# A change to a kernel

A Trainium2 kernel in raw Bass. Each change is traced through the code before it is run; then its result is given, and at the end why.

## The kernel

This version passes the check below. Parts that the changes do not touch are left out, as marked.

~~~python
from contextlib import ExitStack
import concourse.bass as bass
from concourse import mybir
F32 = mybir.dt.float32
F32R = mybir.dt.float32r
I32 = mybir.dt.int32
ALU = mybir.AluOpType
ACT = mybir.ActivationFunctionType
AX = mybir.AxisListType
P = 128
N = 192
CH = 128
# ... lines 13 to 15 left out
NBLK = N // BLOCK_A
# ... lines 17 to 25 left out
NCHUNK = 2 * FF // P
CAPACITY = -(-TOKENS * 5 // (4 * EXPERTS))
EPS5 = 1e-5
# ... lines 29 to 32 left out
def need(eng, sem, value):
    if isinstance(value, int) and value <= 0:
        return
    eng.wait_ge(sem, value)
class Chain:
    def __init__(self, eng, sem):
        self.eng, self.sem, self.count = eng, sem, 0
# ... lines 40 to 43 left out
def load_tiles(eng, dst, src, n, sem, tiles=(0, TPB)):
    lo, hi = tiles
# ... lines 46 to 56 left out
LN_STEPS = 17
def ln_step(nc, dve, step, stepped, before, stats, work, channels, mulv, addv, rstd, shift, plus=0.0):
# ... lines 59 to 64 left out
        ins = v.tensor_tensor(work[:, 0:2, :].rearrange("p k w -> p w k"), stats[:, :, 1:3], stats[:, :, 4:6], ALU.add)
    elif step == 1:
        ins = v.tensor_tensor(diff, stats[:, :, 1], stats[:, :, 4], ALU.subtract)
    elif step == 2:
        ins = v.scalar_tensor_tensor(sq, diff, 0.25 * mulv, diff, ALU.mult, ALU.mult)
    elif step == 3:
        ins = v.scalar_tensor_tensor(var, m2, mulv / channels, sq, ALU.mult, ALU.add)
    elif step == 4:
        ins = v.tensor_scalar(var, var, addv, None, ALU.add)
    elif step == 5:
        ins = v.tensor_scalar(t.bitcast(I32), var.bitcast(I32), 1, None, ALU.arith_shift_right)
    elif step == 6:
        ins = v.tensor_scalar(y.bitcast(I32), t.bitcast(I32), -1.0, float(RSQRT_MAGIC), ALU.mult, ALU.add)
# ... lines 78 to 85 left out
        ins = v.scalar_tensor_tensor(shift, mean2, -0.5, y, ALU.mult, ALU.mult)
# ... lines 87 to 92 left out
    lo, hi = kinds[0], kinds[-1] + 1
# ... lines 94 to 100 left out
        ins = v.tensor_tensor(work[:, 0:2, lo:hi, :].rearrange("p q k w -> p (k w) q"), of[:, :, 1:3], of[:, :, 4:6], ALU.add)
    elif step == 1:
        ins = v.tensor_tensor(diff, of[:, :, 1], of[:, :, 4], ALU.subtract)
    elif step == 2:
        ins = v.scalar_tensor_tensor(sq, diff, 0.25, diff, ALU.mult, ALU.mult)
# ... lines 106 to 109 left out
        ins = v.tensor_scalar(var, var, EPS5, None, ALU.add)
    elif step == 5:
        ins = v.tensor_scalar(t.bitcast(I32), var.bitcast(I32), 1, None, ALU.arith_shift_right)
    elif step == 6:
        ins = v.tensor_scalar(y.bitcast(I32), t.bitcast(I32), -1.0, float(RSQRT_MAGIC), ALU.mult, ALU.add)
# ... lines 115 to 122 left out
        ins = v.scalar_tensor_tensor(shift, mean2, -0.5, y, ALU.mult, ALU.mult)
    ins.then_inc(stepped, 1)
def setup_parts(nc, d, s, ctx, ps):
    sb = lambda name, shape, dt=F32: ctx.enter_context(nc.sbuf_tensor(name, shape, dt))
    sem = lambda name: ctx.enter_context(nc.semaphore(name))
# ... lines 128 to 137 left out
    loaded, ident_made, const_made = sem("setup_loaded"), sem("ident_made"), sem("const_made")
# ... lines 139 to 202 left out
        ident = s["ident"]
# ... lines 204 to 213 left out
PASSES = (("x", 3, 2), ("pp", 1, 4), ("lp", 1, 4), ("ip", 1, 4))
GROUPS_A = []
for _s, (_name, _k, _size) in enumerate(PASSES):
# ... lines 217 to 221 left out
STATS_A = [[] for _ in range(NG_A)]
COEFS_A = [[] for _ in range(NG_A)]
# ... lines 224 to 229 left out
PAIR_OF = ((1, 1), (0, 0), (0, 1), (1, 0))
PAIR_STEPS = LN_STEPS + 2
LP_EARLY = 14
FIRST_LP = [[] for _ in range(NG_A)]
# ... lines 234 to 244 left out
    lo, hi = kinds[0], kinds[-1] + 1
# ... lines 246 to 252 left out
        ins = v.tensor_tensor(work[:, 0:2, lo:hi, :].rearrange("p q k w -> p (k w) q"), of[:, :, 1:3], of[:, :, 4:6], ALU.add)
    elif step == 1:
        ins = v.tensor_tensor(diff, of[:, :, 1], of[:, :, 4], ALU.subtract)
    elif step == 2:
        ins = v.scalar_tensor_tensor(sq, diff, 0.25, diff, ALU.mult, ALU.mult)
    elif step == 3:
        ins = v.scalar_tensor_tensor(var, m2, 1.0 / CH, sq, ALU.mult, ALU.add)
# ... lines 260 to 266 left out
        ins = v.tensor_scalar(t.bitcast(I32), var.bitcast(I32), 1, None, ALU.arith_shift_right)
    elif step == 6:
        ins = v.tensor_scalar(y.bitcast(I32), t.bitcast(I32), -1.0, float(RSQRT_MAGIC), ALU.mult, ALU.add)
# ... lines 270 to 277 left out
        ins = v.scalar_tensor_tensor(shift, mean2, -0.5, y, ALU.mult, ALU.mult)
# ... lines 279 to 289 left out
def operand_loads(bufs, d, name, g, a_lo, a_hi):
    lo, hi = CC * a_lo, CC * a_hi
    view = lambda name, rows, g: d[name][rows, bass.ds(g, 1), lo:hi].rearrange("b o c -> b (o c)")
    to = lambda rows=slice(0, P), shift=0: bufs[name][rows, lo + shift:hi + shift]
    low, high, first, second = slice(0, P), slice(P, N), slice(0, 64), slice(64, P)
# ... lines 295 to 303 left out
def project_phase(nc, d, s):
    with ExitStack() as ctx:
        sb = lambda name, shape, dt=F32: ctx.enter_context(nc.sbuf_tensor(name, shape, dt))
        sem = lambda name: ctx.enter_context(nc.semaphore(name))
# ... lines 308 to 310 left out
        work = sb("work_a", [P, 6, 2, TPB])
        pair_coefs = [sb(f"coefs_{name}", [P, 2, 2, TPB]) for name in ("pl", "ix")]
        stats = [pair_stats[pair][:, k] for pair, k in PAIR_OF]
        coef = [pair_coefs[pair][:, :, k, :] for pair, k in PAIR_OF]
# ... lines 315 to 320 left out
        psT = ctx.enter_context(nc.psum_tensor("psT_a", [P, 2, 512], F32))
        psZ = ctx.enter_context(nc.psum_tensor("psZ_a", [P, 3, 2, 512], F32))
        loaded = [[sem(f"loaded_{name}_{k}") for k in range(len(CHUNKS))] for name, _, _ in PASSES]
        statted = [sem(f"statted_{name}") for name, _, _ in PASSES]
# ... lines 325 to 327 left out
        turned, copied, projected = sem("turned"), sem("copied"), sem("projected")
# ... lines 329 to 348 left out
        def _(sp):
# ... lines 350 to 387 left out
        def norm(wait, engine_op, sem_out, n, G, which, last):
            if ahead(G, 3, last) is None:
                return
            count, (i, g, t0, size) = ahead(G, 3, last)
            if g == 0:
                wait(coefs_ready, coefs_of(n + count // NG_A, i))
            for t in which(i, t0, size):
                ins = engine_op(tiles_in[i][:, t, :], coef[i][:, 0, t:t + 1], coef[i][:, 1, t:t + 1])
            ins.then_inc(sem_out, 1)
        @block.scalar
        def _(act):
            def op(x, r, b):
                return nc.scalar.activation(x, x, ACT.Identity, bias=b, scale=r)
            def copy_turned(n, count, grp):
                i, g, t0, size = grp
                act.wait_ge(turned, NG_A * n + count + 1)
                need(act, projected, NG_A * n + count - 1)
                nc.scalar.copy(xT[:, count % 2, 0:size * P], psT[:, count % 2, 0:size * P]).then_inc(copied, 1)
            def body(n, last):
                for G, (i, g, t0, size) in enumerate(GROUPS_A):
                    norm(act.wait_ge, op, normed_act, n, G, act_tiles, last)
                    nxt = ahead(G, 1, last)
# ... lines 410 to 426 left out
        def _(pool):
            def op(x, r, b):
                return nc.gpsimd.tensor_scalar(x, x, r, b, ALU.mult, ALU.add)
            def wait(sem, value):
                wait_by_event(pool, sem, value, pool_passed)
            def times_ab3(n, g):
                pool.wait_ge(multiplied, NG_A * n + AT_IP + g + 1)
                tiles = slice(4 * g, 4 * g + 4)
# ... lines 435 to 457 left out
        def _(pe):
# ... lines 459 to 462 left out
            def turn(n, count, grp):
                i, g, t0, size = grp
                pe.wait_ge(normed_act, NG_A * n + count + 1)
                pe.wait_ge(normed_pool, NG_A * n + count + 1)
                need(pe, copied, NG_A * n + count - 1)
                for j in range(size):
                    ins = nc.tensor.transpose(psT[:, count % 2, j * P:j * P + P], tiles_in[i][:, t0 + j, :], s["ident"][:])
                ins.then_inc(turned, 1)
            def body(n, last):
                for G, (i, g, t0, size) in enumerate(GROUPS_A):
                    nxt = ahead(G, 1, last)
# ... lines 474 to 485 left out
        def _(dve):
# ... lines 487 to 489 left out
            def stats_of(n, i, t):
                for k in range(len(CHUNKS)):
                    if t == CHUNKS[k][0]:
                        dve.wait_ge(loaded[i][k], 16 * CHUNK_DMAS[k] * (n + 1))
                ins = v.bn_stats(stats[i][:, t, :], tiles_in[i][:, t, :])
                if t == TPB - 1:
                    ins.then_inc(statted[i], 1)
            def coef_step(n, pair, step, kinds=(0, 1)):
                nonlocal chains
                if step == 0:
                    for k in kinds:
                        i = PAIR_OF.index((pair, k))
                        dve.wait_ge(statted[i], n + 1 + (i == 0))
                if step < PAIR_STEPS - 1:
                    pair_step(nc, dve, step, own, LN_STEPS * chains, pair_stats[pair], work, kinds, scales[pair], pair_coefs[pair],
                              coefs_ready)
                else:
                    chains += 1
                    if pair == PAIR_IX and 1 in kinds:
                        dve.wait_ge(coefs_ready, coefs_of(n + 1, 0))
                        v.tensor_copy(s["coef_x"][:, :, TPB * (n + 1):TPB * (n + 2)], coef[0])
            def body(n, last):
                for G, (i, g, t0, size) in enumerate(GROUPS_A):
                    coefs, tiles = COEFS_A[G], STATS_A[G]
                    if n == 0:
                        tiles = FIRST_LP[G] + [entry for entry in tiles if entry[0:2] != (2, 0)]
# ... lines 516 to 570 left out
def triangle_phase(nc, d, s):
    with ExitStack() as ctx:
        sb = lambda name, shape, dt=F32: ctx.enter_context(nc.sbuf_tensor(name, shape, dt))
        sem = lambda name: ctx.enter_context(nc.semaphore(name))
# ... lines 575 to 583 left out
        psT = ctx.enter_context(nc.psum_tensor("psT_b", [P, 2, 2, 512], F32))
        psO = ctx.enter_context(nc.psum_tensor("psO_b", [P, 4, 512], F32))
        loaded = s["operands_loaded"]
        turned, copied, summed, taken = sem("turned_b"), sem("copied_b"), sem("summed_b"), sem("taken_b")
# ... lines 588 to 590 left out
        def place(Q):
            g, q = divmod(Q, PAIR)
            return g, g % 2, q
# ... lines 594 to 602 left out
        def _(sp):
# ... lines 604 to 613 left out
        def _(pe):
            ident = s["ident"]
            def turn(Q):
                g, par, q = place(Q)
                if q == 0:
                    pe.wait_ge(loaded[par], 16 * N_LOADS * (g // 2 + 2 - par))
                need(pe, copied, Q - 1)
                wide, high = psT[:, Q % 2, 0, 0:2 * N], psT[:, Q % 2, 1, 0:2 * N]
                ends = lambda ap: ap.rearrange("p (e j) -> p e j", e=2)[:, :, P:N]
                for half, a in ((wide, 0), (high, P)):
                    for e in range(2):
                        nc.tensor.transpose(half[:, N * e:N * e + P], row(par, "ab1_low", a, 2 * q + e), ident[:])
                    ins = nc.tensor.transpose(ends(half), row(par, "ab1_high", a, 2 * q), ident[:])
                ins.then_inc(turned, 1)
            turn(0)
            for C in range(HID):
# ... lines 630 to 637 left out
                steps = [(sta[:, Q % 2, e, :], mov[:, Q % 2, e, :]) for sta, mov in ((ab1T, pp_now), (lp_now, ab2_now), (sta_now, mov_now))]
# ... lines 639 to 649 left out
        def _(act):
# ... lines 651 to 657 left out
        def _(pool):
# ... lines 659 to 663 left out
        def _(dve):
# ... lines 665 to 669 left out
            def add(tiles, part):
# ... lines 671 to 680 left out
CHUNK_OF = [k for k, (lo, hi) in enumerate(CHUNKS) for _ in range(lo, hi)]
def mix_phase(nc, d, s):
    with ExitStack() as ctx:
        sb = lambda name, shape, dt=F32: ctx.enter_context(nc.sbuf_tensor(name, shape, dt))
        sem = lambda name: ctx.enter_context(nc.semaphore(name))
        x_in, xh = mix_buffers(s)
# ... lines 687 to 692 left out
        stats = sb("stats_c", [P, 2, KINDS_C, TPB, 6])
        stats_t, stats_x = stats[:, :, TRI_KIND], stats[:, :, X2_KIND]
        work = sb("work_c", [P, 6, KINDS_C, TPB])
        psT = ctx.enter_context(nc.psum_tensor("psT_c", [P, 2, 512], F32))
# ... lines 697 to 702 left out
        tri_normed_pool, turned, copied, projected, gated, tri_projected = (
# ... lines 704 to 706 left out
        stepped, shifted_t, coefst_ready, coefs2_ready = (
# ... lines 708 to 711 left out
        def all_pairs(slot, tail=0):
# ... lines 713 to 718 left out
        def there(m, par):
            return not isinstance(m, int) or 0 <= 2 * m + par < NBLK
# ... lines 721 to 734 left out
        def _(sp):
            def slot(m, par, j):
                n = 2 * m + par
                for k, (lo, hi) in enumerate(CHUNKS):
                    if j == hi // 2 - 1:
                        sp.wait_ge(x2_made, PAIRS * n + hi // 2)
                        sp.dma_start(d["s_x2"][bass.ds(n, 1), :, lo * CH:hi * CH].rearrange("o p c -> (o p) c"),
                                     x2[:, par, lo:hi, :].rearrange("p t c -> p (t c)")).then_inc(stored[par][k], 16)
                        if there(m + 1, par):
                            load_tiles(sp, x_in[:, par], d["x"], n + 2, loaded_x[par][k], (lo, hi))
            all_pairs(slot)
            for par in range(2):
                for k in range(len(CHUNKS)):
                    sp.wait_ge(stored[par][k], 16 * NBLK // 2)
        def norm_x(wait, op, sem_out, m, par, j, which):
# ... lines 750 to 755 left out
            if not isinstance(m, int) or PAIRS * n + j > 3:
                wait(turned, PAIRS * n + j - 3)
            op(xh[:, j % 4, which, :], x_in[:, par, t, :], coef_x[:, par, 0, t:t + 1], coef_x[:, par, 1, t:t + 1]
               ).then_inc(sem_out, 1)
        def norm_tri(wait, op, sem_out, m, par, j, which):
# ... lines 761 to 763 left out
            if not isinstance(m, int) or PAIRS * n + j > 3:
                wait(turned, PAIRS * n + j - 3)
# ... lines 766 to 768 left out
        def _(act):
            def op(out, x, r, b):
                return nc.scalar.activation(out, x, ACT.Identity, bias=b, scale=r)
            def copy_turned(m, par, j):
                c = PAIRS * (2 * m + par) + j
                act.wait_ge(turned, c + 1)
                need(act, tri_projected, c - 1)
                nc.scalar.copy(xT[:, j % 2, :], psT[:, j % 2, 0:3 * P]).then_inc(copied, 1)
            def slot(m, par, j):
                c = PAIRS * (2 * m + par) + j
                three, one = after(m, par, j, 3), after(m, par, j, 1)
                if three:
                    norm_x(act.wait_ge, op, normed_act, *three, 0)
                    norm_tri(act.wait_ge, op, tri_normed_act, *three, 0)
                if one:
                    copy_turned(*one)
                act.wait_ge(projected, c + 1)
                need(act, y_made, c - 1)
                nc.scalar.activation(gate[:, j % 2], psZ[:, j % 2, 0:2 * CH].rearrange("p (t c) -> p t c", t=2),
                                     ACT.Sigmoid).then_inc(gated, 1)
# ... lines 789 to 794 left out
        def _(pool):
            def op(out, x, r, b):
                return nc.gpsimd.tensor_scalar(out, x, r, b, ALU.mult, ALU.add)
            def wait(sem, value):
                wait_by_event(pool, sem, value, pool_passed)
            def slot(m, par, j):
                n = 2 * m + par
                three = after(m, par, j, 3)
                if three:
                    norm_x(wait, op, normed_pool, *three, 1)
                    norm_tri(wait, op, tri_normed_pool, *three, 1)
                k = CHUNK_OF[2 * j]
                pool.wait_ge(y_made, PAIRS * n + j + 1)
                if 2 * j == CHUNKS[k][0]:
                    need(pool, stored[par][k], 16 * m)
                if not isinstance(m, int) or m > 0:
                    pool.wait_ge(routed, PAIRS * (n - 2) + j + 1)
                nc.gpsimd.tensor_tensor(x2[:, par, 2 * j:2 * j + 2, :], y[:, j % 2], x_in[:, par, 2 * j:2 * j + 2, :],
                                        ALU.add).then_inc(x2_made, 1)
# ... lines 814 to 818 left out
        def _(pe):
            w_end = s["w_all"][:, 6 * HID:6 * HID + CH]
            def turn(m, par, j):
                c = PAIRS * (2 * m + par) + j
                pe.wait_ge(normed_act, c + 1)
                pe.wait_ge(normed_pool, c + 1)
                need(pe, copied, c - 1)
                for i in range(2):
                    nc.tensor.transpose(psT[:, j % 2, i * P:i * P + P], xh[:, j % 4, i, :], s["ident"][:])
                pe.wait_ge(tri_normed_act, c + 1)
                pe.wait_ge(tri_normed_pool, c + 1)
                nc.tensor.transpose(psT[:, j % 2, 2 * P:3 * P], tri_n[:, j % 4].rearrange("p t c -> p (t c)"), s["ident"][:]
                                    ).then_inc(turned, 1)
            def slot(m, par, j):
                n = 2 * m + par
                c = PAIRS * n + j
                if there(m, par):
                    one = after(m, par, j, 1)
                    if one:
                        turn(*one)
                    pe.wait_ge(copied, c + 1)
# ... lines 840 to 865 left out
        def _(dve):
# ... lines 867 to 877 left out
            def coef_step(m, par, step):
                n = 2 * m + par
                before = LN_STEPS * n
                tri_there, x2_there = there(m, par), there(m - 1, par)
                now = coefs[:, par]
                if step < LN_STEPS:
                    if step == 0:
                        if tri_there:
                            dve.wait_ge(statted_t, n + 1)
                        if x2_there:
                            dve.wait_ge(statted_x, n - 1)
                            need(dve, routed, PAIRS * (n - 3) + 2)
                    ln_pair_step(nc, dve, step, stepped, before, stats[:, par], work, (HID if tri_there else 0, CH if x2_there else 0), now)
                elif step == LN_STEPS:
                    dve.wait_ge(stepped, before + LN_STEPS)
                    if tri_there:
                        v.tensor_scalar(now[:, 1, TRI_KIND, :], now[:, 1, TRI_KIND, :], 1.0, None, ALU.add).then_inc(shifted_t, 1)
                    if x2_there:
                        v.tensor_copy(s["coef_2"][:, :, bass.ds(TPB * (n - 2), TPB)], coef_2[:, par]).then_inc(coefs2_ready, 1)
                elif tri_there:
                    dve.wait_ge(shifted_t, n + 1)
                    zm = s["mask"][:, bass.ds(TPB * n, TPB)].unsqueeze(1).broadcast_to([P, 2, TPB])
                    v.tensor_tensor(coef_t[:, par], coef_t[:, par], zm, ALU.mult).then_inc(coefst_ready, 1)
# ... lines 901 to 907 left out
            def slot(m, par, j):
                n = 2 * m + par
                now, ahead, behind = there(m, par), there(*next_block(m, par)), there(*last_block(m, par))
                first, per = (6, 7) if isinstance(m, int) and (m, par) == (0, 0) else (1, 3)
# ... lines 912 to 937 left out
def load_x2(eng, d, s, n, k):
    lo, hi = CHUNKS[k]
    eng.dma_start(s["x2"][:, lo:hi, :].rearrange("p t c -> p (t c)"),
                  d["s_x2"][bass.ds(n, 1), :, lo * CH:hi * CH].rearrange("o p c -> (o p) c")).then_inc(s["x2_loaded"][k], 16)
def norm_x2(nc, s, n, g, i):
    t = 4 * g + i
    r, b = (s["coef_2"][:, q, bass.ds(TPB * n + t, 1)] for q in range(2))
    ins = nc.vector.tensor_scalar(s["xh_d"][:, g % 2, i, :], s["x2"][:, t, :], r, b, ALU.mult, ALU.add)
    if i == 3:
        ins.then_inc(s["normed_d"], 1)
def route_phase(nc, d, s):
    with ExitStack() as ctx:
        sb = lambda name, shape, dt=F32: ctx.enter_context(nc.sbuf_tensor(name, shape, dt))
        sem = lambda name: ctx.enter_context(nc.semaphore(name))
# ... lines 952 to 964 left out
        b2_row, b1_rows = sb("b2_row", [1, CH]), sb("b1_rows", [NCHUNK, P])
        ps = ctx.enter_context(nc.psum_tensor("ps_route", [P, 4, 512], F32))
        loaded, below_made, own, own_a = sem("route_loaded"), sem("below_made"), sem("dve_own_r"), sem("act_exp")
        summed_shift, mean_made, turned, mean_kept, logits = (
# ... lines 969 to 977 left out
        def _(pool):
# ... lines 979 to 983 left out
        def _(sp):
            sp.dma_start(wr[:], d["Wr"]).then_inc(loaded, 16)
            sp.dma_start(br[:], d["br"].rearrange("(o e) -> o e", o=1)).then_inc(loaded, 16)
            for k in range(len(CHUNKS)):
                load_x2(sp, d, s, 0, k)
            for k in ("gamma", "beta"):
                sp.dma_start(s[k][:], d[k].rearrange("(o c) -> o c", o=1).broadcast_to([P, CH])).then_inc(affine_loaded, 16)
            sp.wait_ge(chosen_made, 1)
            for k in range(2):
                e = sp.value_load(chosen[0:1, k:k + 1], min_val=0, max_val=E - 1)
                at = bass.ds(e, 1)
                half = slice(k * FF // P, (k + 1) * FF // P)
                sp.dma_start(s["w1"][:, k * FF:(k + 1) * FF], d["W1e"][at].rearrange("o c f -> (o c) f")).then_inc(experts_loaded, 16)
                sp.dma_start(w2_raw[:, half, :], d["W2e"][at].rearrange("o (c p) d -> p (o c) d", p=P)).then_inc(experts_loaded, 16)
                sp.dma_start(b1_rows[half, :], d["b1e"][at].rearrange("o (c p) -> (o c) p", p=P)).then_inc(experts_loaded, 16)
                sp.dma_start(b2_raw[0:1, k, :], d["b2e"][at]).then_inc(experts_loaded, 16)
# ... lines 1000 to 1002 left out
        def _(pe):
# ... lines 1004 to 1007 left out
            nc.tensor.matmul(ps[:, 0, 0:1], mean[:], ones[:, 0:1], start=False, stop=True).then_inc(turned, 1)
            pe.wait_ge(mean_kept, 1)
            pe.wait_ge(loaded, 32)
# ... lines 1011 to 1015 left out
            nc.tensor.transpose(ps[:, 0, 0:NCHUNK], b1_rows[:], s["ident"][0:NCHUNK, 0:NCHUNK]).then_inc(b1_turned, 1)
# ... lines 1017 to 1019 left out
        def _(act):
            act.wait_ge(max_made, 1)
            nc.scalar.activation(vec[:, 0], ps[0:1, 1, 0:E], ACT.Exp, bias=scal[:, 0:1], accum_out=scal[:, 1:2]).then_inc(own_a, 1)
            act.wait_ge(probs_ready, 1)
            nc.scalar.activation(vec[:, 3], vec[:, 2], ACT.Exp, bias=scal[:, 3:4], accum_out=scal[:, 4:5]).then_inc(own_a, 1)
# ... lines 1025 to 1027 left out
        def _(dve):
# ... lines 1029 to 1032 left out
            dve.wait_ge(s["routed"], PAIRS * NBLK)
            v.tensor_copy(mean[:], s["psR"][:, 0:CH]).then_inc(mean_made, 1)
            dve.wait_ge(turned, 1)
# ... lines 1036 to 1051 left out
            L(v.tensor_tensor(sq[:, 0], sq[:, 0], sq[:, 1], ALU.add))
# ... lines 1053 to 1064 left out
            L(v.reduce_sum(val[:], pick_v[:], AX.X))
            v.tensor_tensor(scal[:, 5:6], val[:, 1:2], val[:, 0:1], ALU.subtract).then_inc(gap_made, 1)
            dve.wait_ge(own_a, 3)
            L(v.tensor_scalar(scal[:, 9:10], scal[:, 6:7], 1.0, None, ALU.add))
            L(v.reciprocal(w_pair[:, 0:1], scal[:, 9:10]))
            v.tensor_tensor(w_pair[:, 1:2], scal[:, 6:7], w_pair[:, 0:1], ALU.mult).then_inc(weights_made, 1)
            dve.wait_ge(s["x2_loaded"][0], 16)
            for g in range(2):
                for k in range(4):
                    norm_x2(nc, s, 0, g, k)
            dve.wait_ge(weights_spread, 1)
            L(v.tensor_copy(w_col[:], ps[:, 2, 0:2]))
            dve.wait_ge(experts_loaded, 8 * 16)
            L(v.tensor_scalar(b2_raw[:, 1, :], b2_raw[:, 1, :], w_col[0:1, 1:2], None, ALU.mult))
            v.scalar_tensor_tensor(b2_row[:], b2_raw[:, 0, :], w_col[0:1, 0:1], b2_raw[:, 1, :], ALU.mult, ALU.add).then_inc(b2_made, 1)
            for k in range(2):
                half = slice(k * FF // P, (k + 1) * FF // P)
                v.tensor_scalar(s["w2"][:, half, :], w2_raw[:, half, :], w_col[:, k:k + 1], None, ALU.mult)
            L(v.tensor_copy(s["w1_high"][:], s["w1"][:]))
            v.tensor_tensor(s["w1_low"][:], s["w1"][:], s["w1_high"][:].bitcast(F32), ALU.subtract)
            dve.wait_ge(b2_spread, 1)
            v.tensor_copy(s["b2"][:], ps[:, 3, 0:CH])
# ... lines 1087 to 1093 stand in the diff
        sem = lambda name: ctx.enter_context(nc.semaphore(name))
# ... lines 1095 to 1101 stand in the diff
        psT = ctx.enter_context(nc.psum_tensor("psT_d", [P, 2, 512], F32))
        psH = ctx.enter_context(nc.psum_tensor("psH_d", [P, NCHUNK, 512], F32))
        psY = ctx.enter_context(nc.psum_tensor("psY_d", [P, 2, 512], F32))
# ... lines 1105 to 1143 stand in the diff
                else:
# ... lines 1145 to 1342 stand in the diff
    d = dict(x=grid(x), lp=grid(l_pair), pp=grid(protein_pair), ip=grid(inter_pair), zm=z_mask.rearrange("o a b -> (o a) b"),
             ln_g=ln_g, ln_b=ln_b, lnc_g=lnc_g, lnc_b=lnc_b, Wg1=Wg1, bg1=bg1, Wg2=Wg2, bg2=bg2, Wg3=Wg3, bg3=bg3,
             W1=W1, b1=b1, W2=W2, b2=b2, W3=W3, b3=b3, Wend=Wend, bend=bend, Wsum=Wsum, bsum=bsum,
             Wr=Wr, br=br, W1e=W1e, b1e=b1e, W2e=W2e, b2e=b2e, gamma=gamma, beta=beta, out=grid(out))
    scratch = lambda name, shape: nc.dram_tensor(name, shape, F32, kind="Internal").ap()
    d["s_ab"] = scratch("scratch_ab", (N, 2 * NCG, N * CC))
    d["s_pp"] = scratch("scratch_pp", (N, NCG, N * CC))
    d["s_lp"] = scratch("scratch_lp", (N, NCG, N * CC))
    d["s_x2"] = scratch("scratch_x2", (NBLK, P, TPB * CH))
    with ExitStack() as ctx:
        s = {}
        for name, shape in (("ident", [P, P]), ("ones", [P, P]), ("w_all", [P, 6 * HID + CH]), ("ws2", [P, 2 * CH]),
                            ("mask", [P, NBLK * TPB]), ("coef_x", [P, 2, NBLK * TPB]), ("coef_2", [P, 2, NBLK * TPB]),
                            ("w1", [P, 2 * FF]), ("w2", [P, NCHUNK, CH]), ("b1", [P, NCHUNK]), ("b2", [P, CH]),
                            ("gamma", [P, CH]), ("beta", [P, CH])):
            s[name] = ctx.enter_context(nc.sbuf_tensor(name, shape, F32))
        for name in ("w1_high", "w1_low"):
            s[name] = ctx.enter_context(nc.sbuf_tensor(name, [P, 2 * FF], F32R))
        s["x2_loaded"] = [ctx.enter_context(nc.semaphore(f"loaded_d_{k}")) for k in range(len(CHUNKS))]
        s["normed_d"], s["routed"] = (ctx.enter_context(nc.semaphore(k)) for k in ("normed_d", "routed"))
        chunk_sems = lambda name: [ctx.enter_context(nc.semaphore(f"{name}_{k}")) for k in range(len(CHUNKS))]
        s["loaded_x"] = [chunk_sems(f"loaded_xc{par}") for par in range(2)]
        s["operands_loaded"] = [ctx.enter_context(nc.semaphore(f"loaded_{k}")) for k in ("even", "odd")]
        s["shared"] = ctx.enter_context(nc.sbuf_tensor("shared", [P, SPARE + len(PASSES) * TPB * CH], F32))
        s["operands"] = operand_views(s["shared"])
        s["x2"], s["xh_d"] = ffn_inputs(s)
        with nc.sbuf_tensor("tri", [P, NBLK * TPB, HID], F32) as tri:
# ... lines 1370 to 1372 left out
            with nc.psum_tensor("psR", [P, 512], F32) as psR:
# ... lines 1374 to 1377 left out
_CONV = ['l_pair', 'protein_pair', 'inter_pair', 'z_mask', 'ln_g', 'ln_b', 'lnc_g', 'lnc_b', 'Wg1', 'bg1', 'Wg2', 'bg2',
         'Wg3', 'bg3', 'W1', 'b1', 'W2', 'b2', 'W3', 'b3', 'Wend', 'bend', 'Wsum', 'bsum']
_FFN = ['Wr', 'br', 'W1', 'b1', 'W2', 'b2', 'gamma', 'beta']
_INS = ['x'] + ['L0_conv_' + n for n in _CONV] + ['L0_ffn_' + n for n in _FFN]
def kernel(**inputs):
# ... lines 1383 to 1388 left out
    for name in _INS:
        a = _np.ascontiguousarray(inputs[name])
        arrays[f"in_{name}_dram"] = a
        args.append(nc.dram_tensor(f"in_{name}_dram", a.shape, _mybir.dt.from_np(a.dtype), kind="ExternalInput").ap())
# ... lines 1393 to 1396 left out
~~~

## The check

Each version is built for the chip and then run in the instruction-level simulator with its race detector on. The run must end, and the outputs must be finite and agree with the reference within bounds. A version can fail by a data race, a semaphore race, a deadlock, NaN or inf, wrong values, a read of memory that it has not written, or a refusal by the build. The simulator fills memory that was never written with NaN and refuses most reads of bytes that still belong to an earlier tile. The race detector takes semaphore waits and drains, with what follows from them, as order. Queue order serves between TensorE's matmuls and transposes, except in the row-tile case below; on another engine it does not order a compute instruction's write after an earlier compute instruction's read, whatever the distance. It also counts as data races, when nothing orders them, two engines on one PSUM bank and 32-partition quadrant, reads included; two matmuls from different row tiles of one tiling mode into one bank and quadrant; and two Pool instructions in which different Q7 cores both read or both write the same 16 partitions, the cores being counted from each operand's start partition. A wait on an engine's compute instruction covers its earlier compute instructions. Most reads of SBUF or PSUM bytes last written under another tensor's name are refused, padding included.

## Change 1, to the kernel above

~~~diff
--- before.py
+++ after.py
@@ -1087,7 +1087,27 @@
             dve.wait_ge(b1_turned, 1)
             v.tensor_copy(s["b1"][:], ps[:, 0, 0:NCHUNK])
 GROUPS_D = TPB // 4
-SCALE_LAG, FINISH_LAG = 9, 10
+SLOTS_D = GROUPS_D * NBLK
+CHAINS_D = [(GROUPS_D * n + lo, GROUPS_D * n + hi) for n in range(NBLK)
+            for lo, hi in (((0, 6),) if n < 8 else ((0, 3), (3, 6)) if n < NBLK - 1 else ((0, 2), (2, 4), (4, 6)))]
+CHAIN_D = {G: c for c, (first, end) in enumerate(CHAINS_D) for G in range(first, end)}
+STEPS_D, SCALED_IN = {}, {}
+for _c, (_first, _end) in enumerate(CHAINS_D):
+    _split = 7 if _end - _first > 2 else LN_STEPS
+    for _step in range(LN_STEPS):
+        STEPS_D.setdefault(_end + 1 + (_step >= _split), []).append((_c, _step))
+_G, _slot = 0, 0
+while _G < SLOTS_D:
+    _pair = _slot >= SLOTS_D or (_slot > GROUPS_D * 8 and _slot % 2 == 1)
+    for _k in range(1 + _pair):
+        if _G < SLOTS_D and _slot > max(s_ for s_, steps in STEPS_D.items() if CHAIN_D[_G] in [c for c, _ in steps]):
+            SCALED_IN.setdefault(_slot, []).append(_G)
+            _G += 1
+    _slot += 1
+LAST_D = max(SCALED_IN) + 1
+ON_POOL = {groups[1] for _slot, groups in SCALED_IN.items() if len(groups) > 1 and _slot < SLOTS_D}
+SPLIT_D = {G for _slot, groups in SCALED_IN.items() if _slot >= SLOTS_D for G in groups}
+U_RING = 4
 def ffn_phase(nc, d, s):
     with ExitStack() as ctx:
         sb = lambda name, shape, dt=F32: ctx.enter_context(nc.sbuf_tensor(name, shape, dt))
@@ -1095,7 +1115,7 @@
         G4 = 4 * CH
         x2 = s["x2"]
         x2b, vv, o_buf = sb("x2_beta", [P, 2, TPB, CH]), sb("ffn_sum", [P, 2, TPB, CH]), sb("out_buf", [P, TPB, CH])
-        xh, xb, u = s["xh_d"], sb("xh_b2", [P, 3, 4, CH]), sb("u_d", [P, 2, 4, CH])
+        xh, xb, u = s["xh_d"], sb("xh_b2", [P, 3, 4, CH]), sb("u_d", [P, U_RING, 4, CH])
         xT_high, xT_low = sb("xT_high", [P, 2, G4], F32R), sb("xT_low", [P, 2, G4], F32R)
         hT = sb("hT", [P, 2, NCHUNK, G4])
         stats, work, coef = sb("stats_d", [P, TPB, 6]), sb("work_d", [P, 6, TPB]), sb("coef_d", [P, 2, 2, TPB])
@@ -1105,39 +1125,24 @@
         loaded, stored = s["x2_loaded"], [sem(f"stored_out_{i}") for i in range(len(CHUNKS))]
         normed = s["normed_d"]
         turned, copied, raised, gelued, lowered = (sem(f"{k}_d") for k in ("turned", "copied", "raised", "gelued", "lowered"))
-        xb_made, x2b_made, v_made, u_made, u_made_dve, scaled, final = (
-            sem(k) for k in ("xb_made", "x2b_made", "v_made", "u_made", "u_made_dve", "scaled", "final"))
+        xb_made, x2b_made, v_made, u_made, u_made_dve, u_made_pool, scaled, final = (
+            sem(k) for k in ("xb_made", "x2b_made", "v_made", "u_made", "u_made_dve", "u_made_pool", "scaled", "final"))
         split = sem("split_d")
         statted, stepped = sem("statted_d"), sem("coef_stepped_d")
         block = ctx.enter_context(nc.Block())
-        NG, HALF = GROUPS_D, NBLK // 2
-        def loops(eng, slot, tail=0):
-            for par in range(2):
-                for g in range(NG):
-                    slot(0, par, g)
-            with eng.Fori(1, HALF - 1) as m:
-                for par in range(2):
-                    for g in range(NG):
-                        slot(m, par, g)
-            for par in range(2):
-                for g in range(NG):
-                    slot(HALF - 1, par, g)
-            for k in range(tail):
-                slot(HALF, k // NG, k % NG)
-        def at(m, par, g):
-            return NG * (2 * m + par) + g
-        def there(m):
-            return not isinstance(m, int) or 0 <= m < HALF
-        def other(m, par, g, k):
-            step, rest = divmod(NG * par + g + k, 2 * NG)
-            m = m + step if step else m
-            return (m,) + divmod(rest, NG) if there(m) else None
+        NG = GROUPS_D
+        def place(G):
+            return G // NG, G // NG % 2, G % NG
+        def made_by(groups, G):
+            return sum(k <= G for k in groups)
+        by_act = [G for G in range(SLOTS_D) if G not in ON_POOL]
         @block.sync
         def _(sp):
-            def store(m, par, k):
-                n = 2 * m + par
+            def store(G):
+                n, par, g = place(G)
+                k = g // 2
                 lo, hi = CHUNKS[k]
-                sp.wait_ge(final, NG * n + hi // 4)
+                sp.wait_ge(final, G + 1)
                 if hi <= LOW:
                     sp.dma_start(d["out"][bass.ds(BLOCK_A * n + lo, hi - lo), 0:P, :].rearrange("a b c -> b a c"),
                                  o_buf[:, lo:hi, :]).then_inc(stored[k], 16)
@@ -1145,198 +1150,199 @@
                     for h in range(2):
                         sp.dma_start(d["out"][bass.ds(BLOCK_A * n + HALF_A * h, HALF_A), P:N, :].rearrange("a b c -> b a c"),
                                      o_buf[64 * h:64 * h + 64, lo:hi, :]).then_inc(stored[k], 16)
-            def slot(m, par, g):
-                nxt = other(m, par, g, NG)
-                if there(m) and nxt and g % 2 == 1:
-                    sp.wait_ge(normed, at(m, par, g) + 1)
-                    sp.wait_ge(x2b_made, at(m, par, g) + 1)
-                    load_x2(sp, d, s, 2 * nxt[0] + nxt[1], g // 2)
-                done = other(m, par, g, -FINISH_LAG)
-                if done and done[2] % 2 == 1:
-                    store(done[0], done[1], done[2] // 2)
-            loops(sp, slot, FINISH_LAG)
+            for S in range(LAST_D + 1):
+                if S + NG < SLOTS_D and S % 2 == 1:
+                    sp.wait_ge(normed, S + 1)
+                    sp.wait_ge(x2b_made, S + 1)
+                    load_x2(sp, d, s, S // NG + 1, S % NG // 2)
+                for G in SCALED_IN.get(S - 1, []):
+                    if G % 2 == 1:
+                        store(G)
             for k in range(len(CHUNKS)):
                 sp.wait_ge(stored[k], 16 * CHUNK_DMAS[k] * NBLK)
-        def scale_op(op, m, par, g, tiles, made):
+        def chain_done(eng, G):
+            eng.wait_ge(stepped, LN_STEPS * (CHAIN_D[G] + 1))
+        def scale_op(op, G, tiles, made):
+            n, par, g = place(G)
             for i in tiles:
                 t = 4 * g + i
-                ins = op(u[:, g % 2, i, :], vv[:, par, t, :], coef[:, par, 0, t:t + 1], coef[:, par, 1, t:t + 1])
+                ins = op(u[:, G % U_RING, i, :], vv[:, par, t, :], coef[:, par, 0, t:t + 1], coef[:, par, 1, t:t + 1])
             ins.then_inc(made, 1)
         @block.scalar
         def _(act):
             def op(out, x, r, b):
                 return nc.scalar.activation(out, x, ACT.Identity, bias=b, scale=r)
-            def copy_turned(m, par, g):
-                act.wait_ge(turned, at(m, par, g) + 1)
-                need(act, raised, NCHUNK * (at(m, par, g) - 1))
-                nc.scalar.copy(xT_high[:, g % 2, :], psT[:, g % 2, :]).then_inc(copied, 1)
-            def slot(m, par, g):
-                if there(m):
-                    G = at(m, par, g)
+            def copy_turned(G):
+                act.wait_ge(turned, G + 1)
+                need(act, raised, NCHUNK * (G - 1))
+                nc.scalar.copy(xT_high[:, G % 2, :], psT[:, G % 2, :]).then_inc(copied, 1)
+            copy_turned(0)
+            for S in range(LAST_D + 1):
+                if S < SLOTS_D:
                     for f in range(NCHUNK):
-                        act.wait_ge(raised, NCHUNK * G + f + 1)
+                        act.wait_ge(raised, NCHUNK * S + f + 1)
                         if f == 0:
-                            need(act, lowered, G - 1)
-                        nc.scalar.activation(hT[:, g % 2, f, :], psH[:, f, :], ACT.Gelu, bias=s["b1"][:, f:f + 1]).then_inc(gelued, 1)
-                nxt, old = other(m, par, g, 1), other(m, par, g, -SCALE_LAG)
-                if there(m) and nxt:
-                    copy_turned(*nxt)
-                if old:
-                    act.wait_ge(stepped, LN_STEPS * (2 * old[0] + old[1] + 1))
-                    need(act, final, at(*old) - 1)
-                    scale_op(op, *old, range(4) if there(m) else range(2), u_made)
-            copy_turned(0, 0, 0)
-            loops(act, slot, SCALE_LAG)
+                            need(act, lowered, S - 1)
+                        nc.scalar.activation(hT[:, S % 2, f, :], psH[:, f, :], ACT.Gelu, bias=s["b1"][:, f:f + 1]).then_inc(gelued, 1)
+                if S + 1 < SLOTS_D:
+                    copy_turned(S + 1)
+                for G in SCALED_IN.get(S, []):
+                    if G not in ON_POOL:
+                        chain_done(act, G)
+                        need(act, final, G - U_RING + 1)
+                        scale_op(op, G, range(2) if G in SPLIT_D else range(4), u_made)
         @block.tensor
         def _(pe):
-            def turn(m, par, g):
-                pe.wait_ge(normed, at(m, par, g) + 1)
-                need(pe, split, at(m, par, g) - 1)
+            def turn(G):
+                pe.wait_ge(normed, G + 1)
+                need(pe, split, G - 1)
                 for i in range(4):
-                    ins = nc.tensor.transpose(psT[:, g % 2, i * P:i * P + P], xh[:, g % 2, i, :], s["ident"][:])
+                    ins = nc.tensor.transpose(psT[:, G % 2, i * P:i * P + P], xh[:, G % 2, i, :], s["ident"][:])
                 ins.then_inc(turned, 1)
-            def lower(m, par, g):
-                pe.wait_ge(gelued, NCHUNK * (at(m, par, g) + 1))
-                need(pe, v_made, at(m, par, g) - 1)
+            def lower(G):
+                pe.wait_ge(gelued, NCHUNK * (G + 1))
+                need(pe, v_made, G - 1)
                 for i in range(4):
                     for f in range(NCHUNK):
-                        ins = nc.tensor.matmul(psY[:, g % 2, i * CH:i * CH + CH], hT[:, g % 2, f, i * P:i * P + P],
+                        ins = nc.tensor.matmul(psY[:, G % 2, i * CH:i * CH + CH], hT[:, G % 2, f, i * P:i * P + P],
                                                s["w2"][:, f, :], start=(f == 0), stop=(f == NCHUNK - 1))
                 ins.then_inc(lowered, 1)
-            def slot(m, par, g):
-                one, nxt = other(m, par, g, -1), other(m, par, g, 1)
-                if there(m):
-                    G = at(m, par, g)
-                    pe.wait_ge(copied, G + 1)
-                    pe.wait_ge(split, G + 1)
-                    for f in range(NCHUNK):
-                        need(pe, gelued, NCHUNK * (G - 1) + f + 1)
-                        high, low = (s[w][:, f * P:f * P + P] for w in ("w1_high", "w1_low"))
-                        nc.tensor.matmul(psH[:, f, :], high, xT_high[:, g % 2, :], start=True, stop=False)
-                        nc.tensor.matmul(psH[:, f, :], high, xT_low[:, g % 2, :], start=False, stop=False)
-                        nc.tensor.matmul(psH[:, f, :], low, xT_high[:, g % 2, :], start=False, stop=True).then_inc(raised, 1)
-                    if nxt:
-                        turn(*nxt)
-                if one:
-                    lower(*one)
-            turn(0, 0, 0)
-            loops(pe, slot, 1)
+            turn(0)
+            for G in range(SLOTS_D):
+                pe.wait_ge(copied, G + 1)
+                pe.wait_ge(split, G + 1)
+                for f in range(NCHUNK):
+                    need(pe, gelued, NCHUNK * (G - 1) + f + 1)
+                    high, low = (s[w][:, f * P:f * P + P] for w in ("w1_high", "w1_low"))
+                    nc.tensor.matmul(psH[:, f, :], high, xT_high[:, G % 2, :], start=True, stop=False)
+                    nc.tensor.matmul(psH[:, f, :], high, xT_low[:, G % 2, :], start=False, stop=False)
+                    nc.tensor.matmul(psH[:, f, :], low, xT_high[:, G % 2, :], start=False, stop=True).then_inc(raised, 1)
+                if G + 1 < SLOTS_D:
+                    turn(G + 1)
+                if G > 0:
+                    lower(G - 1)
+            lower(SLOTS_D - 1)
         @block.gpsimd
         def _(pool):
+            def op(out, x, r, b):
+                return nc.gpsimd.tensor_scalar(out, x, r, b, ALU.mult, ALU.add)
             def spread(row):
                 return row.unsqueeze(1).broadcast_to([P, 4, CH])
-            def times_gamma(m, par, g):
-                pool.wait_ge(u_made, at(m, par, g) + 1)
-                first_split = NG * NBLK - SCALE_LAG
-                if isinstance(m, int) and at(m, par, g) >= first_split:
-                    pool.wait_ge(u_made_dve, at(m, par, g) - first_split + 1)
-                nc.gpsimd.tensor_tensor(u[:, g % 2], u[:, g % 2], spread(s["gamma"][:]), ALU.mult).then_inc(scaled, 1)
-            def add_rows(m, par, g):
-                G, k = at(m, par, g), CHUNK_OF[4 * g]
+            def times_gamma(G):
+                if G in ON_POOL:
+                    chain_done(pool, G)
+                    need(pool, final, G - U_RING + 1)
+                    scale_op(op, G, range(4), u_made_pool)
+                    pool.wait_ge(u_made_pool, made_by(ON_POOL, G))
+                else:
+                    pool.wait_ge(u_made, made_by(by_act, G))
+                    if G in SPLIT_D:
+                        pool.wait_ge(u_made_dve, made_by(SPLIT_D, G))
+                nc.gpsimd.tensor_tensor(u[:, G % U_RING], u[:, G % U_RING], spread(s["gamma"][:]), ALU.mult).then_inc(scaled, 1)
+            def add_rows(G):
+                n, par, g = place(G)
+                k = CHUNK_OF[4 * g]
                 pool.wait_ge(normed, G + 1)
                 need(pool, v_made, G - 2)
-                nc.gpsimd.tensor_tensor(xb[:, g % 3], xh[:, g % 2], spread(s["b2"][:]), ALU.add).then_inc(xb_made, 1)
+                nc.gpsimd.tensor_tensor(xb[:, G % 3], xh[:, G % 2], spread(s["b2"][:]), ALU.add).then_inc(xb_made, 1)
                 if 4 * g == CHUNKS[k][0]:
-                    pool.wait_ge(loaded[k], 16 * (2 * m + par + 1))
+                    pool.wait_ge(loaded[k], 16 * (n + 1))
                 need(pool, final, G - 2 * NG + 1)
                 nc.gpsimd.tensor_tensor(x2b[:, par, 4 * g:4 * g + 4, :], x2[:, 4 * g:4 * g + 4, :], spread(s["beta"][:]),
                                         ALU.add).then_inc(x2b_made, 1)
-            def slot(m, par, g):
-                old, nxt = other(m, par, g, -FINISH_LAG), other(m, par, g, 1)
-                if old:
-                    times_gamma(*old)
-                if there(m) and nxt:
-                    add_rows(*nxt)
-            add_rows(0, 0, 0)
-            loops(pool, slot, FINISH_LAG)
+            add_rows(0)
+            for S in range(LAST_D + 1):
+                for G in SCALED_IN.get(S - 1, []):
+                    times_gamma(G)
+                if S + 1 < SLOTS_D:
+                    add_rows(S + 1)
         @block.vector
         def _(dve):
             v = nc.vector
-            def norm(m, par, g, i):
-                G = at(m, par, g)
+            def norm(G, i):
+                n, par, g = place(G)
                 if i == 0:
                     k = CHUNK_OF[4 * g]
                     if 4 * g == CHUNKS[k][0]:
-                        dve.wait_ge(loaded[k], 16 * (2 * m + par + 1))
+                        dve.wait_ge(loaded[k], 16 * (n + 1))
                     need(dve, turned, G - 1)
                     need(dve, xb_made, G - 1)
-                norm_x2(nc, s, 2 * m + par, g, i)
-            def split_low(m, par, g):
-                G = at(m, par, g)
+                norm_x2(nc, s, n, g, i)
+            def split_low(G):
                 dve.wait_ge(copied, G + 1)
                 need(dve, raised, NCHUNK * (G - 1))
-                v.tensor_tensor(xT_low[:, g % 2, :], psT[:, g % 2, :], xT_high[:, g % 2, :].bitcast(F32), ALU.subtract
+                v.tensor_tensor(xT_low[:, G % 2, :], psT[:, G % 2, :], xT_high[:, G % 2, :].bitcast(F32), ALU.subtract
                                 ).then_inc(split, 1)
-            def stats_of(m, par, g, i):
+            def stats_of(G, i):
+                n, par, g = place(G)
                 if i == 0:
-                    dve.wait_ge(v_made, at(m, par, g) + 1)
+                    dve.wait_ge(v_made, G + 1)
                 ins = v.bn_stats(stats[:, 4 * g + i, :], vv[:, par, 4 * g + i, :])
                 if i == 3:
                     ins.then_inc(statted, 1)
-            def coef_step(m, par, step):
-                n = 2 * m + par
-                before = LN_STEPS * n
+            def coef_step(c, step):
+                first, end = CHAINS_D[c]
+                n, par, g = place(first)
+                tiles = slice(4 * g, 4 * (g + end - first))
                 if step == 0:
-                    dve.wait_ge(statted, NG * (n + 1))
-                    need(dve, stepped, before)
-                    need(dve, u_made, NG * (n - 1))
-                ln_step(nc, dve, step, stepped, before, stats, work, CH, 1.0, EPS5, coef[:, par, 0, :], coef[:, par, 1, :])
-            def add_residual(m, par, g):
-                G = at(m, par, g)
+                    dve.wait_ge(statted, end)
+                    need(dve, stepped, LN_STEPS * c)
+                    need(dve, scaled, NG * (n - 1))
+                ln_step(nc, dve, step, stepped, LN_STEPS * c, stats[:, tiles], work[:, :, tiles], CH, 1.0, EPS5,
+                        coef[:, par, 0, tiles], coef[:, par, 1, tiles])
+            def add_residual(G):
+                n, par, g = place(G)
                 dve.wait_ge(lowered, G + 1)
                 dve.wait_ge(xb_made, G + 1)
-                need(dve, u_made, G - 2 * NG + 1)
-                v.tensor_tensor(vv[:, par, 4 * g:4 * g + 4, :], psY[:, g % 2, :].rearrange("p (t c) -> p t c", t=4), xb[:, g % 3],
+                need(dve, scaled, G - 2 * NG + 1)
+                v.tensor_tensor(vv[:, par, 4 * g:4 * g + 4, :], psY[:, G % 2, :].rearrange("p (t c) -> p t c", t=4), xb[:, G % 3],
                                 ALU.add).then_inc(v_made, 1)
-            def scale(m, par, g):
-                dve.wait_ge(stepped, LN_STEPS * (2 * m + par + 1))
-                need(dve, final, at(m, par, g) - 1)
-                scale_op(lambda out, x, r, b: v.tensor_scalar(out, x, r, b, ALU.mult, ALU.add), m, par, g, range(2, 4), u_made_dve)
-            def finish(m, par, g):
-                n, k = 2 * m + par, CHUNK_OF[4 * g]
-                dve.wait_ge(scaled, at(m, par, g) + 1)
+            def scale_late(G):
+                chain_done(dve, G)
+                need(dve, final, G - U_RING + 1)
+                scale_op(lambda out, x, r, b: v.tensor_scalar(out, x, r, b, ALU.mult, ALU.add), G, range(2, 4), u_made_dve)
+            def finish(G):
+                n, par, g = place(G)
+                k = CHUNK_OF[4 * g]
+                dve.wait_ge(scaled, G + 1)
                 if 4 * g == CHUNKS[k][0]:
                     need(dve, stored[k], 16 * CHUNK_DMAS[k] * n)
                 tiles = slice(4 * g, 4 * g + 4)
-                v.tensor_tensor(o_buf[:, tiles, :], u[:, g % 2], x2b[:, par, tiles, :], ALU.add).then_inc(final, 1)
-            FIRST_STEPS = 7
-            def slot(m, par, g):
-                one, two, old = (other(m, par, g, -k) for k in (1, 2, FINISH_LAG))
-                nxt, nxt2 = (other(m, par, g, k) if there(m) else None for k in (1, 2))
-                whole = other(m, par, g, -(NG + g))
-                steps = []
-                if g == 1 and whole:
-                    steps = list(range(FIRST_STEPS))
-                if g == 2 and whole:
-                    steps = list(range(FIRST_STEPS, LN_STEPS))
+                v.tensor_tensor(o_buf[:, tiles, :], u[:, G % U_RING], x2b[:, par, tiles, :], ALU.add).then_inc(final, 1)
+            split_low(0)
+            for S in range(LAST_D + 1):
+                steps = list(STEPS_D.get(S, []))
+                early = len(steps) - 9
                 def step():
                     if steps:
-                        coef_step(whole[0], whole[1], steps.pop(0))
+                        coef_step(*steps.pop(0))
                 for i in range(4):
-                    if g == 2:
+                    if early > 0:
                         step()
-                    if two:
-                        stats_of(*two, i)
+                        early -= 1
+                    if 2 <= S < SLOTS_D + 2:
+                        stats_of(S - 2, i)
                 for i in range(4):
                     step()
-                    if nxt2:
-                        norm(*nxt2, i)
+                    if S + 2 < SLOTS_D:
+                        norm(S + 2, i)
                 step()
-                if old:
-                    finish(*old)
-                step()
-                if nxt:
-                    split_low(*nxt)
+                if S < SLOTS_D:
+                    for G in SCALED_IN.get(S - 1, []):
+                        finish(G)
+                        step()
+                if S + 1 < SLOTS_D:
+                    split_low(S + 1)
                 while steps:
                     step()
-                if not there(m):
-                    late = other(m, par, g, -SCALE_LAG)
-                    if late:
-                        scale(*late)
-                if one:
-                    add_residual(*one)
-            split_low(0, 0, 0)
-            loops(dve, slot, FINISH_LAG)
+                if 1 <= S < SLOTS_D + 1:
+                    add_residual(S - 1)
+                for G in SCALED_IN.get(S, []):
+                    if G in SPLIT_D:
+                        scale_late(G)
+                if S >= SLOTS_D:
+                    for G in SCALED_IN.get(S - 1, []):
+                        finish(G)
 def metaformer_kernel(nc, x, l_pair, protein_pair, inter_pair, z_mask, ln_g, ln_b, lnc_g, lnc_b, Wg1, bg1, Wg2, bg2,
                       Wg3, bg3, W1, b1, W2, b2, W3, b3, Wend, bend, Wsum, bsum, Wr, br, W1e, b1e, W2e, b2e, gamma, beta, out):
     grid = lambda ap: ap.rearrange("o a b c -> (o a) b c")
~~~

### Trace

1. Hunks in order.
   - Hunk 1: the lag constants go. Module tables `CHAINS_D`, `CHAIN_D`, `STEPS_D`, `SCALED_IN`, `ON_POOL`, `SPLIT_D` and `U_RING = 4` come in.
   - Hunk 2: `u_d` grows from 2 to 4 slots.
   - Hunk 3: new semaphore `u_made_pool`; Fori loops give way to unrolled `for S in range(LAST_D + 1)`; `store` takes G and waits on `final`.
   - Hunk 4, SP/ACT: loads, stores, `copy_turned` and `scale_op` go by G; `u` ring index is `G % U_RING`.
   - Hunk 4, PE: same matmuls, indices by G, PSUM banks `G % 2`.
   - Hunk 4, Pool: some groups are scaled on Pool; waits are `made_by` counts.
   - Hunk 4, DVE: `coef_step(c, step)` works on tile slices of `stats`, `work`, `coef`. The placement of steps inside a slot changes through `early`.

2. Constants. `BLOCK_A` and `TPB` are on left-out lines. A block stores BLOCK_A full tiles plus half as many folded ones, so TPB = 1.5 * BLOCK_A. Chains end at `lo, hi` = 6 per block and must cover `GROUPS_D`, which gives GROUPS_D = 6, TPB = 24, BLOCK_A = 16, NBLK = 192 / 16 = 12 and SLOTS_D = 72.

3. Chains. n = 0..7 give c 0..7, (0,6)..(42,48). n = 8..10 give c 8..13: (48,51), (51,54), (54,57), (57,60), (60,63), (63,66). n = 11 gives c 14..16: (66,68), (68,70), (70,72). With `_split = 7`, slot end+1 gets steps 0..6 and slot end+2 gets steps 7..16: slots 7/8, ..., 49/50, 52/53, 55/56, 58/59, 61/62, 64/65, 67/68. Chains of two groups have `_split = LN_STEPS` = 17, so all 17 steps fall in slot end+1: 69, 71, 73. No slot is shared by two chains.

4. `SCALED_IN`. Slot 9 holds G0 and slot 48 holds G39. Slot 49 holds 40, 41; slot 50 none (G42 needs a slot above 50); 51 holds 42, 43; 52: 44; 53: 45, 46; 54: 47; 55: 48, 49; 56: 50; 57: 51, 52; 58: 53; 60: 54; 61: 55, 56; 63: 57, 58; 64: 59; 66: 60; 67: 61, 62; 69: 63, 64; 70: 65; 71: 66, 67; 72: 68, 69; 74: 70, 71. LAST_D = 75. Each G appears once, in ascending order, so counts by G hold.

5. Is `u` safe with four slots? Scaling G waits `need(..., final, G - U_RING + 1)`. G = 41 waits final >= 38, so G37, the last user of slot 1, has been read by `finish`. For a Pool group, `pool.wait_ge(u_made_pool, made_by(ON_POOL, G))` stands between the scaling and the gamma multiply; for 41 the value is 1. The operands are SBUF only, which is legal for Pool. For a split group, `u_made` and `u_made_dve` are both awaited. This closes.

6. Are `coef` and `vv` overwritten too early? Both have two block parities. `coef_step` step 0 now waits `need(dve, scaled, NG * (n - 1))`: at c8, n = 8, scaled >= 42, which covers blocks up to 6 whichever engine did the scaling. `add_residual` waits scaled >= G - 11, so G - 12 has been consumed. `scaled` rises only after the gamma multiply, which waits for the scaling. Closed.

7. Does `finish` stall the early slots? In slot 50 DVE finishes 40 and 41. ACT scales 40 in its slot 49 after `copy_turned(50)`, which needs `turned` from xh 50, normed by DVE in slot 48. Pool scales 41 in its iteration 50 and needs `stepped` >= 17 * 7, reached by slot 44. Nothing there depends on a later DVE instruction. Closed.

8. Are the `stats` overwrites ordered against chain reads? In slot 8 there are 10 steps, so `early` = 1: step 7 of chain 0 is issued ahead of `stats_of(6, 0)`. The waits inside `ln_step` are left out, but that placement puts a chained step first, as the former g == 2 branch did. No failure is shown by the printed lines.

9. Slots with `early` > 0 issue steps before or between the four `stats_of` calls. Which chains can bear that? Slot end+1 also holds `stats_of(S - 2, i)` = `stats_of(end - 1, i)`, whose i == 3 instruction gives `statted` its increment number `end`. Step 0 waits `dve.wait_ge(statted, end)`. So step 0 must come after the first loop.
   - Seven steps: `early = 7 - 9` = -2, so step 0 waits for the second loop. Slot 7: statted reaches 6 from `stats_of(5, 3)`, then step 0 waits for 6. Good.
   - Ten steps: `early` = 1, but the popped step is number 7, already past step 0. Good.
   - Seventeen steps: `early = 17 - 9` = 8, positive at i = 0.

10. Slot 69 by hand. `STEPS_D[69]` = [(14, 0), ..., (14, 16)]. DVE has run `stats_of` for S - 2 = 0..66, the last in slot 68, so `statted` = 67. At i = 0, `if early > 0: step()` calls `coef_step(14, 0)`, whose `first, end` = 66, 68. It emits `dve.wait_ge(statted, 68)`. The only increment to 68 is `stats_of(67, 3)`, which DVE itself issues later in the same loop, at i = 3.

11. Can another engine supply the 68th increment? `statted` is incremented only by `ins.then_inc(statted, 1)` in `stats_of`, in the vector block. Could the wait be passed over? No: `coef_step` places it in DVE's own in-order stream ahead of the instruction it needs. Does this depend on the inferred constants? Hardly: the last block always uses two-group chains, and 17 steps in slot end+1 always put step 0 first. DVE therefore stops in slot 69 on every schedule.

12. Consequences. `norm(71)`, `split_low(70)` and `add_residual(68)` never issue. PE stops at `split` >= 71 and SP at a later `final`, and the run cannot end.

13. Remaining places. PSUM: `psT`, `psH`, `psY` keep their indices and their waits on `copied`, `split`, `raised`, `gelued`, `v_made`. For `o_buf`, `stored[k]` >= 16 * CHUNK_DMAS[k] * n is awaited at the first group of each chunk. SBUF grows by 2 * 4 * 128 * 4 = 4096 bytes per partition in `u_d`; the total cannot be formed from the printed lines, which leaves a small doubt about space.

14. Weighing. The self-wait of DVE in slot 69, `statted` 67 against 68, is certain on every schedule. No race was found in the slots before it, and the ring, `coef` and `vv` reuse close by their waits. The forecast is a hang: DVE waits for an increment that its own later instruction would make.

Verdict before the run: it deadlocks (chance of passing: 3 in 100).

### Result

The version deadlocked.

~~~text
DeadlockException: Deadlock detected!
simulate(): machine quiescent with 5 timeline(s) still parked — deadlock:
  Core 0: DVE waits for an instruction of its own.
  Core 0: DVE is stuck at I-27918 (EventSemaphore, just before kernel.py:65): statted_d (Sem222) is 67 and must be >= 68. DVE I-27930 (BNStats, kernel.py:1280) would add 1, but comes 8 instructions after this wait, on the same engine; 4 more instructions would add to it.
  Core 0: PL is stuck at I-25978 (EventSemaphore, just before kernel.py:1247): normed_d (Sem103) is 71 and must be >= 72. DVE I-27944 (TensorScalarPtr, kernel.py:945) would add 1, but comes 17 instructions after I-27918, where DVE is stuck.
  Core 0: ACT is stuck at I-22349 (EventSemaphore, just before kernel.py:1186): raised_d (Sem210) is 280 and must be >= 281. PE I-25324 (Matmult, kernel.py:1219) would add 1, but comes 3 instructions after I-25321, where PE is stuck; 7 more instructions would add to it.
  Core 0: PE is stuck at I-25321 (EventSemaphore, just before kernel.py:1217): split_d (Sem221) is 70 and must be >= 71. DVE I-27949 (TensorTensor, kernel.py:1274) would add 1, but comes 20 instructions after I-27918, where DVE is stuck; 1 more instruction would add to it.
  Core 0: SP is stuck at I-21161 (DMACopy, kernel.py:1147): final (Sem220) is 63 and must be >= 64. DVE I-27976 (TensorTensor, kernel.py:1311) would add 1, but comes 35 instructions after I-27918, where DVE is stuck; 8 more instructions would add to it.
~~~

## Trying a fix

Steps 9 to 11 found this: DVE stands before line 65 with `statted_d` at 67, needing 68, and the `BNStats` 8 instructions later would add it. A repair must hold step 0 behind the `stats_of` loop; mending `early` also cures slots 71 and 73.

~~~diff
--- before.py
+++ after.py
@@ -1313,5 +1313,5 @@
             for S in range(LAST_D + 1):
                 steps = list(STEPS_D.get(S, []))
-                early = len(steps) - 9
+                early = len(steps) - 9 if steps and steps[0][1] > 0 else 0
                 def step():
                     if steps:
~~~

With `early` at 0 where a chain begins, `stats_of(67, 3)`, `stats_of(69, 3)` and `stats_of(71, 3)` precede the waits for 68, 70 and 72. Slots of ten steps keep their placement, and `while steps` still empties seventeen within the slot. Scaling of 68 to 71 waits for `final` 65 to 68, all made one slot earlier or more. No space is added. A race in the tail that the hang hid remains a small risk. Chance of passing: 91 in 100.

The patched version passed the check.

The run confirms that step 0 now follows its increments in slots 69, 71 and 73, and that the tail holds under the race detector; it was not run on a chip. The patch cures the fault. It gives up the issue of chain steps among the `stats_of` calls in those three slots, which no chain whose step 0 waits for the fourth call could have had. The ring, Pool scaling and shorter chains stay.

## Why change 1 failed

The rule comes from the code and the message: a wait cannot be met by a later instruction of its own in-order stream. Before the change, only the `g == 2` branch issued steps ahead of `stats_of`, and its list began at `FIRST_STEPS`. Step 0, issued at g == 1, came after that loop.

A chip would hang too. The Trainium skill's page "PSUM — Partial Sum Buffer" calls the VectorE queue strict FIFO, and its page "Debugging Trainium Hangs" names unsatisfiable semaphore waits as a cause.

The trace in hindsight. The forecast of a hang was right. Steps 9 and 10 decided it, and step 11 closed the escape.

Recounted, these hold: 17 chains, `LAST_D` 75, `final` >= 38 for group 41, `scaled` >= 42 for n = 8, and 4096 bytes of growth.

Step 1 places the unrolled loops in hunk 3, which drops the `Fori` helper; the `for S in range(LAST_D + 1)` loops stand in hunk 4. Nothing later rests on that. Step 2 inferred the sizes from left-out lines, and the counts in the message agree with them. Step 8 rested on the unseen waits of `ln_step`; the patched version keeps that placement in the slots of ten steps and passed.

The space doubt in step 13 is settled, as the kernel was built and simulated. The patched version keeps the ring, Pool scaling and `coef` reuse, so its pass bears out steps 5 and 6 as well.

To carry over. When a schedule table changes how many steps fall in one slot, recompute every issue position derived from that count. For every list, check that no step waits for a count that only a later instruction of the same engine can complete.
